# A change to a kernel

A Trainium2 kernel in raw Bass. Each change is traced through the code before it is run; then its result is given, and at the end why.

## The inputs

From the reference program:

~~~python
kernel_name = 'mk_xattn_seq_d1_seqx_r2_432b35'
~~~

The reference program's inputs, by name, type and shape:

~~~text
x: float32 [16, 256, 512]
ctx_1024: float32 [16, 256, 512]
fside_BxSx2_0: float32 [16, 256, 2]
fside_BxS2x2_0: float32 [16, 256, 2]
mask_BxS2_bf1: bool [16, 256]
L0_xattn_q_norm_g: float32 [512]
L0_xattn_q_norm_b: float32 [512]
L0_xattn_kv_norm_g: float32 [512]
L0_xattn_kv_norm_b: float32 [512]
L0_xattn_in_proj_w: float32 [1536, 512]
L0_xattn_in_proj_b: float32 [1536]
L0_xattn_out_proj_w: float32 [512, 512]
L0_xattn_out_proj_b: float32 [512]
L0_xattn_spatial_scale: float32 [16]
L0_xattn_spatial_offset: float32 [16]
L0_xattn_mlp_norm_g: float32 [512]
L0_xattn_mlp_norm_b: float32 [512]
L0_xattn_mlp_w1: float32 [2048, 512]
L0_xattn_mlp_b1: float32 [2048]
L0_xattn_mlp_w2: float32 [512, 2048]
L0_xattn_mlp_b2: float32 [512]
~~~

## The kernel

This version passes the check below. Parts that the changes do not touch are left out, as marked.

~~~python
import itertools
import math
from contextlib import ExitStack
import concourse.bass as bass
from concourse import mybir
F32 = mybir.dt.float32
F16 = mybir.dt.float16
BF16 = mybir.dt.bfloat16
U8 = mybir.dt.uint8
ALU = mybir.AluOpType
ACT = mybir.ActivationFunctionType
AX = mybir.AxisListType
P = 128
LN_EPS = 1e-05
TINY = 1e-20
HI, LO = 0, 1
# ... lines 17 to 25 left out
    def wait_ge(self, sem, value):
        if value > self.reached.get(id(sem), 0):
            self.reached[id(sem)] = value
            self.engine.wait_ge(sem, value)
def due(slot, first, every, count):
    k, rest = divmod(slot - first, every)
    return (k,) if rest == 0 and 0 <= k < count else ()
def build_block(nc, x, ctx, tok_xy, q_xy, mask, w_qkv, w_o, w_1, w_2, cols, b_o, b_2, sp_scale, sp_offset, out, w2_dram):
    B, L, D = x.shape
    T = ctx.shape[1]
    H = sp_scale.shape[1]
    HD = D // H
    FF = w_1.shape[1]
    KT = D // P
    LC, TC = L // P, T // P
    HG, HPG = H // 4, 4
    MT = FF // P
# ... lines 43 to 48 left out
    with es:
        ARENA, ARENA_END = 16512, 229344
        at, top = {}, [ARENA]
        def sb(name, shape, dt, off=None):
            size = mybir.dt.size(dt)
            for n in shape[1:]:
                size *= n
            if off is None:
                off = top[0]
                top[0] += (size + 31) // 32 * 32
                assert top[0] <= ARENA_END, (name, top[0])
            at[name] = off
            return nc.alloc_sbuf_tensor_at(name, shape, dt, offset=off)
        SOFT_RING, NAT_RING, PT_RING, STACK_RING, DIST_RING, X1_RING, U_RING, HID_RING, W2_RING = 6, 4, 9, 2, 2, 6, 2, 2, 3
# ... lines 63 to 84 left out
        w_sec = [sb(f"w_{n}", [P, 2, KT, D], F16) for n in "qkvo"]
        w_1_sb = sb("w_1", [P, 2, KT, FF], F16)
        w_2_sb = sb("w_2", [P, W2_RING, 2, D], F16)
        raw = sb("raw", [P, 4, D], F32)
        x1_n = sb("x1_n", [P, D], F32)
        x_nat = sb("x_nat", [P, 2, 2, D], F16)
        xT = sb("xT", [P, XT_RING, 2, 2 * KT, P], F16)
        w_2_last = sb("w_2_last", [P, CH, 2, D], F16, at["xT"])
        qk_parts = sb("qk_parts", [P, 3, 3, L], F16)
        stack = sb("stack", [P, STACK_RING, HPG, 2, L], F16)
        soft = sb("soft", [P, SOFT_RING, LC, T], F32)
# ... lines 96 to 101 stand in the diff
        attnT = sb("attnT", [P, 2, HG, L], F16)
        x1 = sb("x1", [P, X1_RING, D], F32)
        opening = [at["x1"] + (X1_RING - 1) * D * 4]
        def early(name, shape, dt):
            off = opening[0]
            opening[0] += (math.prod(shape[1:]) * mybir.dt.size(dt) + 31) // 32 * 32
            assert opening[0] <= at["x1"] + X1_RING * D * 4
# ... lines 109 to 150 left out
        ps_qk = bank("ps_qk")
        ps_vo = bank("ps_vo")
        ps_up = [bank("ps_up0"), bank("ps_up1")]
        ps_down = [bank("ps_down0"), bank("ps_down1")]
        def sem(name):
            return es.enter_context(nc.semaphore(name))
        def sems(name, count):
            return [sem(f"{name}{i}") for i in range(count)]
        DMA = 16
        G_Q, B_Q, G_KV, B_KV, B_IN, G_M, B_M, B_1 = 0, 4, 8, 12, 16, 28, 32, 36
        SEC_Q, SEC_K, SEC_V, SEC_O = range(4)
        ITEM, GROUP, BATCH = 1, HPG, H
# ... lines 163 to 179 left out
        LAST_CHUNK = B * N_CHUNKS - 1
        LAST_STEP = N_STEPS - CH
        HALF = D // 2
        FIRST_SLOT, LAST_SLOT = -32, DOWN + N_STEPS + 5
        s_cols, s_small, s_bo, s_b2, s_mask, s_id = [sem(n) for n in ("s_cols", "s_small", "s_bo", "s_b2", "s_mask", "s_id")]
        s_raw, s_st, s_ag, s_ve, s_rs, s_ap = sems("s_raw", 4), sem("s_st"), sem("s_ag"), sem("s_ve"), sem("s_rs"), sem("s_ap")
        s_xhi, s_xlo, s_xt = sem("s_xhi"), sem("s_xlo"), sems("s_xt", 4)
        s_qk, s_qkhi, s_qklo, s_stack = sem("s_qk"), sem("s_qkhi"), sem("s_qklo"), sems("s_stack", STACK_RING)
        s_v, s_vhi, s_vlo = sem("s_v"), sem("s_vhi"), sem("s_vlo")
# ... lines 189 to 192 left out
        s_pt, s_pv, s_ahi, s_alo = sems("s_pt", PT_RING), sem("s_pv"), sem("s_ahi"), sem("s_alo")
        s_res, s_xbo, s_o, s_x1, s_xb2 = sems("s_res", X1_RING), sem("s_xbo"), sem("s_o"), sem("s_x1"), sem("s_xb2")
        s_hst, s_hag, s_hve, s_hrs, s_hap = [sem(n) for n in ("s_hst", "s_hag", "s_hve", "s_hrs", "s_hap")]
        s_hhi, s_hlo, s_ht = sem("s_hhi"), sem("s_hlo"), sems("s_ht", 2)
        s_m1, s_u, s_gelu, s_hidhi, s_hidlo, s_m2, s_out = [
            sem(n) for n in ("s_m1", "s_u", "s_gelu", "s_hidhi", "s_hidlo", "s_m2", "s_out")]
        s_w2, s_store = sems("s_w2_", W2_RING), sems("s_store", X1_RING)
        s_w2l, s_last = sem("s_w2l"), sem("s_last")
        s_w, s_wk, s_wq, s_wc = sems("s_w", 2), sems("s_wk", KT), sems("s_wq", KT), [sems(f"s_wc{i}_", 2) for i in range(C_STAGES)]
        s_colsq, s_colsum, s_tot, s_mix, s_n2, s_pow, s_gs, s_cst = [
            sem(n) for n in ("s_colsq", "s_colsum", "s_tot", "s_mix", "s_n2", "s_pow", "s_gs", "s_cst")]
# ... lines 204 to 209 stand in the diff
        N_W, AT_W1, AT_W2 = 12, 4, 8
        BIAS_K, BIAS_Q, BIAS_V, BIAS_1 = 2, 4, 5, 6
# ... lines 212 to 223 stand in the diff
        def p_unit(run):
            return 1.0 if run < FIRST_RUNS else 1.0 / P_SCALE
        def attended(i):
            return i // HPG + 1 if i < FIRST else FIRST_HG + (i - FIRST) // RUN + 1
        def run_groups(run):
            first = 2 * run % HG
# ... lines 230 to 240 left out
        def n_qk(G, which):
            return 2 * G + which + 1
# ... lines 243 to 255 left out
        def v_ready(b, tt):
            return (s_vhi, n_half(b, tt)) if b < 2 else (s_vlo, n_half(b, tt) - FIRST_TILES)
        vo_uses = []
        for slot in range(FIRST_SLOT, LAST_SLOT):
# ... lines 260 to 262 left out
        def vo_bank(use):
            return ps_pv if use[0] == "o" and use[2] == 0 else ps_vo
        in_vo = [use for use in vo_uses if vo_bank(use) is ps_vo]
# ... lines 266 to 272 stand in the diff
            return v_ready(b, n)
        x_rows = x.rearrange("b (c p) d -> (b c) p d", p=P)
        c_rows = ctx.rearrange("b (c p) d -> (b c) p d", p=P)
        out_rows = out.rearrange("b (c p) d -> (b c) p d", p=P)
        ps_bias = {SEC_K: ps_down[0], SEC_Q: ps_down[1], SEC_V: ps_pv}
        ROWS = 32 * (KT - 1) + 1
        ps_bias_1, ps_tot = ps_up[1], ps_up[0]
        MIX = {0: 0, 1: 1, 2: 0, 4: 2, 5: 2, 6: 2, 7: 2}
        BIASED = (0, 1, 2, 4, 5, 6, 7)
        spread_of = ps_up[1][:, 0:3 * P]
        def gram_of(w):
            return (ps_up[1] if w == AT[SEC_O] else ps_tot)[:, P:2 * P]
        def of_tensor(w):
            return slice(13 + w, 14 + w)
        fill = attnT[:, HI, 0:2, :]
        mask_kept = stack[97:97 + B, 0, 0, 0, :]
        def row_of(sec):
            return row_q if sec == SEC_Q else row_kv
        def bias_rows(bank):
            return bank[0:ROWS, 0:P]
        def bias_turned(bank, c):
            return bank[:, c * P:c * P + ROWS]
        def bias_columns(bank, c):
            return bank[:, c * P:(c + 1) * P].rearrange("p (q r) -> p q r", q=KT)[:, :, 0]
        def pair(which):
            return slice(2 * which, 2 * which + 2)
        def at_tile(slot, steady, *early):
            for b, slots in enumerate(early):
                yield from ((b, n) for n in range(4) if slot == slots[n])
            for n in range(4):
                for b in due(slot, steady[n] + BATCH * len(early), BATCH, B - len(early)):
                    yield b + len(early), n
# ... lines 305 to 310 left out
        def after_first(slot, steady, second):
            if slot == second:
# ... lines 313 to 318 stand in the diff
            return 1 - G % 2
# ... lines 320 to 326 stand in the diff
        def w_src(sec):
            src = w_o if sec == SEC_O else w_qkv[:, sec * D:(sec + 1) * D]
            return src.rearrange("(k p) n -> p k n", p=P)
# ... lines 330 to 359 left out
        def sync_program(engine):
            e, gate = engine, Gate(engine)
            def load_tile(b, n):
                gate.wait_ge(s_xlo, n_tile(b - 1, n))
                e.dma_start(raw[:, n, :], (c_rows if n < 2 else x_rows)[b * 2 + n % 2]).then_inc(s_raw[n], DMA)
            def load_coordinates(b):
                gate.wait_ge(s_sq, 4 * b)
                gate.wait_ge(s_ht[0], DMA * (b - 2))
                e.dma_start(tok_rows[:], tok_xy[b:b + 1].to_broadcast([P, 2, T])).then_inc(s_xy, DMA)
            def stack_copies(G):
                b, ring = G // HG, G % STACK_RING
# ... lines 371 to 384 stand in the diff
                    gate.wait_ge(s_pv, attended(i - PT_RING))
                src = p_nat[:, i % NAT_RING, :, :, :].rearrange("p w c t -> p (w c t)")
                e.dma_start_transpose(pT[:, i % PT_RING, :, :], src).then_inc(s_pt[i % PT_RING], DMA)
            def keep_mask():
                gate.wait_ge(s_mrow, 2)
                e.dma_start(mask_kept, mask_row[:]).then_inc(s_mkept, DMA)
            def x_turn(b, n):
                gate.wait_ge(s_xlo, n_tile(b, n))
                if n < 2:
                    gate.wait_ge(s_qk, n_qk(4 * (b - 2) + 3, 1))
# ... lines 395 to 401 stand in the diff
                gate.wait_ge(s_wlo, n_piece(4, 1))
                if b == 1:
                    for ring in range(2):
                        gate.wait_ge(s_w2st[ring], n_made((MT - 1 - ring) // W2_RING * W2_RING + ring))
                e.dma_start_transpose(hT[:, b % 2, tt, :, :], h_nat[:, tt, :, :].rearrange("p w d -> p (w d)")).then_inc(s_ht[tt], DMA)
            def load_residual(t):
                ring = t % X1_RING
                if t == 0:
                    gate.wait_ge(s_wlo, n_piece(3, 1))
                if t == 2:
                    gate.wait_ge(s_wlo, n_piece(6, KT - 1))
# ... lines 413 to 420 left out
            def load_w2(s):
                ring = s % W2_RING
# ... lines 423 to 453 left out
            def load_small():
                e.dma_start(scale_neg[:], sp_scale.to_broadcast([P, H])).then_inc(s_small, DMA)
                e.dma_start(offset_sb[:], sp_offset.to_broadcast([P, H])).then_inc(s_small, DMA)
                e.dma_start(q_neg[:], q_xy).then_inc(s_small, DMA)
            def load_mask():
                e.dma_start(mask_u8[:], mask).then_inc(s_mask, DMA)
            def load_out_bias():
                e.dma_start(b_o_sb[:], b_o.to_broadcast([P, D])).then_inc(s_bo, DMA)
            def load_mlp_bias():
                e.dma_start(b_2_sb[:], b_2.to_broadcast([P, D])).then_inc(s_b2, DMA)
# ... lines 464 to 469 stand in the diff
                for sec, at_slot in ((SEC_V, -25), (SEC_O, -14)):
                    if slot == at_slot:
# ... lines 472 to 485 stand in the diff
                    p_turn(FIRST + i)
                for b, n in at_tile(slot, (-18, -17, -9, -8), (-27, -26, -20, -19), (5, 6, 8, 9), (14, 15, 23, 24)):
# ... lines 488 to 494 stand in the diff
                if slot == DOWN - 2 + LAST_STEP - MT:
                    load_w2_last()
                for b, n in at_tile(slot, (-33, -32, -21, -20), (-32, -32, -30, -30), (-2, -1, 2, 3), (6, 7, 11, 12)):
# ... lines 498 to 500 left out
                for tt in range(LC):
                    for b in due(slot, 18 + tt, BATCH, B):
                        load_residual(2 * b + tt)
                    for b in due(slot, DOWN + MT + 2 + tt, BATCH, B):
# ... lines 505 to 515 left out
        def tensor_program(engine):
            e, gate = engine, Gate(engine)
            def weight_bias(sec):
# ... lines 519 to 522 left out
                for k in range(KT):
# ... lines 524 to 527 left out
                    for q in range(KT):
                        mm = e.matmul(ps_bias[sec][32 * q:32 * q + 1, 0:P], cols_sb[:, b_ln + k:b_ln + k + 1], w_stage[sec][:, k, q * P:(q + 1) * P],
# ... lines 530 to 535 left out
            def turn_bias_1():
                gate.wait_ge(s_row, ROW_1)
                for c in range(N_CHUNKS):
                    mm = e.transpose(bias_turned(ps_bias_1, c), rows_1[0:ROWS, c * P:(c + 1) * P], ident[0:ROWS, 0:ROWS])
                mm.then_inc(s_bturn)
            def w1_bias(c, k):
                gate.wait_ge(s_wc[STAGE_OF[c]][k // 2], n_staged(c))
                for q in range(KT):
                    mm = e.matmul(ps_bias_1[32 * q:32 * q + 1, c * P:(c + 1) * P], cols_sb[:, B_M + k:B_M + k + 1], staged(c, k)[:, q * P:(q + 1) * P],
                                  start=(k == 0), stop=(k == KT - 1))
                if k == KT - 1:
                    mm.then_inc(s_brow)
            def value_bias_out():
                gate.wait_ge(s_bcol, BIAS_V)
                gate.wait_ge(s_w[1], DMA)
                for k in range(KT):
                    mm = e.matmul(ps_pv[:], bias_v[:, k, :], w_stage[SEC_O][:, k, :], start=(k == 0), stop=(k == KT - 1))
                mm.then_inc(s_brow_o)
            def column_totals():
                gate.wait_ge(s_colsum, 1)
                gate.wait_ge(s_id, ID_ONES)
                e.matmul(ps_tot[:, 0:13], one[:].to_broadcast([P, P]), sums[:, 0:13], start=True, stop=True).then_inc(s_tot)
            def total(w):
                gate.wait_ge(s_mix, 4)
                gate.wait_ge(s_top, 1)
                gate.wait_ge(s_n2, AT[SEC_O] if w == AT_W1 else w)
                gate.wait_ge(s_wh, w + 1 if w != AT[SEC_O] else w + 2)
                factors = (mix_top[:, MIX[w]:MIX[w] + 1] if w in MIX else one[:]).to_broadcast([P, P])
                e.matmul(ps_tot[:, of_tensor(w)], factors, ssq[:, w:w + 1], start=True, stop=True).then_inc(s_tot)
            def mix_spread():
                gate.wait_ge(s_mix, 4)
                gate.wait_ge(s_id, ID_EYE)
                for n in range(3):
                    mm = e.matmul(spread_of[:, n * P:(n + 1) * P], mix[:, n:n + 1].to_broadcast([P, P]), ident[:], start=True, stop=True)
                mm.then_inc(s_spread)
            def landed(w, k):
                if w < 2:
                    gate.wait_ge((s_wk if w == AT[SEC_K] else s_wq)[k], DMA)
                elif w < AT_W1:
                    gate.wait_ge(s_w[w - 2], DMA)
                else:
                    gate.wait_ge(s_wc[STAGE_OF[w - AT_W1]][k // 2], n_staged(w - AT_W1))
            def gram(w):
                if w == AT[SEC_O]:
                    gate.wait_ge(s_top, 1)
                elif w == AT_W1:
                    gate.wait_ge(s_n2, w - 1)
                else:
                    gate.wait_ge(s_n2, w)
                    gate.wait_ge(s_wh, w)
                for k in range(KT):
                    landed(w, k)
                    rows = upper_halves(w, k)
                    for q in range(KT):
                        block = rows[:, q * P:(q + 1) * P]
                        mm = e.matmul(gram_of(w), block, block, start=(k == 0 and q == 0), stop=(k == KT - 1 and q == KT - 1))
                mm.then_inc(s_gram)
            def qk_project():
                for G in range(N_HG):
                    b, hg = divmod(G, HG)
# ... lines 596 to 607 stand in the diff
                                yield
            def vo_project():
                for use in vo_uses:
                    kind, b, tt = use
                    if kind == "v":
                        gate.wait_ge(s_xt[tt], DMA * (b + 1))
                        gate.wait_ge(s_wlo, AT[SEC_V] + 1)
                    else:
                        gate.wait_ge(s_alo, 2 * b + 2)
                        gate.wait_ge(s_wlo, AT[SEC_O] + 1)
                    gate.wait_ge(*vo_empty(use))
                    bank = vo_bank(use)
                    for k in range(KT):
                        for xp, wp in PASSES:
                            first, last = (k, xp, wp) == (0, 0, 0), (k, xp, wp) == (KT - 1,) + PASSES[-1]
                            if kind == "v":
                                mm = e.matmul(bank[:], xT_of(b, 0)[:, tt, xp * KT + k, :],
                                              w_sec[SEC_V][:, wp, k, :], start=first, stop=last)
                            else:
                                mm = e.matmul(bank[:], attnT[:, xp, k, tt * P:(tt + 1) * P],
# ... lines 628 to 631 left out
            def scores(i):
                ring, j = (i // 4) % STACK_RING, i % 4
# ... lines 634 to 636 left out
                for lc in range(LC):
                    mm = e.matmul(ps_s[:, lc * T:(lc + 1) * T], stack[0:97, ring, j, query, lc * P:(lc + 1) * P],
# ... lines 639 to 692 left out
            def mlp_down(s):
# ... lines 694 to 699 left out
                for tt in range(LC):
                    if m == 0:
                        gate.wait_ge(s_out, 2 * (b - 1) + tt + 1)
                    for hp, wp in PASSES:
                        left, first, last = hid[:, chunk % HID_RING, i, hp, tt * P:(tt + 1) * P], (m, hp, wp) == (0,) + PASSES[0], (m, hp, wp) == (MT - 1,) + PASSES[-1]
                        if 2 * b + tt == N_TILES - 1:
                            for part in range(2):
                                mm = e.matmul(last_banks[part][:, 0:HALF], left, w_2_sb[:, s % W2_RING, wp, part * HALF:(part + 1) * HALF], start=first, stop=last)
                        else:
                            mm = e.matmul(ps_down[tt][:], left, w_2_sb[:, s % W2_RING, wp, :], start=first, stop=last)
                mm.then_inc(s_m2)
            def mlp_down_last():
                gate.wait_ge(s_w2l, CH * DMA)
                for bank, tt, at_col in ((ps_down[0][:], 0, slice(0, D)), (last_banks[0][:, 0:HALF], 1, slice(0, HALF)), (last_banks[1][:, 0:HALF], 1, slice(HALF, D))):
                    for i in range(CH):
                        gate.wait_ge(s_hidlo, LAST_CHUNK + 1 + 2 * i // CH)
                        for hp, wp in PASSES:
                            mm = e.matmul(bank, hid[:, LAST_CHUNK % HID_RING, i, hp, tt * P:(tt + 1) * P], w_2_last[:, i, wp, at_col],
# ... lines 718 to 725 left out
            def keep_busy(bank, count):
                gate.wait_ge(s_wlo, AT[SEC_K] + 1)
                for _ in range(count):
                    e.matmul(bank[:], w_sec[SEC_K][:, HI, 0, 0:P], w_sec[SEC_K][:, HI, 0, :], start=True, stop=True)
# ... lines 730 to 732 left out
            qk, vo, vo_ready, o_left = qk_project(), vo_project(), 0, 0
            for slot in range(FIRST_SLOT, LAST_SLOT + 1):
# ... lines 735 to 741 stand in the diff
                    scores(slot + 1)
                for i in due(slot, 3, ITEM, FIRST):
                    turn(i)
                for sec, at_slot in ((SEC_K, -31), (SEC_Q, -29), (SEC_V, -3)):
                    if slot == at_slot:
# ... lines 747 to 804 left out
        def scalar_program(engine):
# ... lines 806 to 842 left out
            def qk_hi(G, which):
# ... lines 844 to 848 left out
                src, hi, _ = qk_of(G, which)
                twice = src.rearrange("p (o l) -> p o l", o=1).to_broadcast([P, 2, L])
                e.activation(hi, twice, ACT.Identity, bias=qk_bias(G, which)).then_inc(s_qkhi)
            def exps(i):
                ring = i % SOFT_RING
# ... lines 854 to 867 left out
                e.activation(pT_whole[:, i % PT_RING, :, :].rearrange("p c l -> p (c l)"), ps_down[i % 2][:], ACT.Copy).then_inc(s_whole)
            def attn_hi(run):
# ... lines 870 to 875 stand in the diff
                gate.wait_ge(s_bias, H * (b - DIST_RING + 1))
                gate.wait_ge(s_d2, b)
# ... lines 878 to 886 left out
            def up_out(s):
# ... lines 888 to 893 left out
                e.activation(u[:, chunk % U_RING, i, :], ps_up[s % 2][:, 0:L], ACT.Identity, scale=up_scale[:, chunk % N_CHUNKS:chunk % N_CHUNKS + 1],
                             bias=bias_1[:, s % MT:s % MT + 1]).then_inc(s_u)
# ... lines 896 to 901 left out
                tile = u[:, LAST_CHUNK % U_RING, half_chunk(part), :]
                e.activation(tile, tile, ACT.Gelu).then_inc(s_gelu)
# ... lines 904 to 909 stand in the diff
                    for G in due(slot, QK_PROJ + 2 * which + 1, GROUP, N_HG):
# ... lines 911 to 915 left out
                for i in due(slot, 4, ITEM, FIRST):
                    whole(i)
                for i in due(slot, 0, ITEM, N_ITEMS):
# ... lines 919 to 931 left out
                for sec, at_slot in ((SEC_K, -24), (SEC_Q, -24), (SEC_V, 0)):
                    if slot == at_slot:
# ... lines 934 to 936 left out
                for sec, at_slot in ((SEC_K, -25), (SEC_Q, -20), (SEC_V, -3)):
                    if slot == at_slot:
                        weight_hi(sec, range(KT))
                for half_of in due(slot, 1, ITEM, 2):
                    weight_hi(SEC_O, range(2 * half_of, 2 * half_of + 2))
# ... lines 942 to 954 stand in the diff
                for part in due(slot, UP + CH * LAST_CHUNK + 2, CH // 2, 2):
# ... lines 956 to 958 left out
        def vector_program(engine):
# ... lines 960 to 963 left out
            def mix_columns():
                gate.wait_ge(s_tot, 1)
                for n, (g, shift) in enumerate(((2, 3), (0, 1), (7, 8))):
                    e.scalar_tensor_tensor(out=mix[:, n:n + 1], in0=ps_tot[:, shift:shift + 1], scalar=1.0 / D, in1=sums[:, g:g + 1],
                                           op0=ALU.mult, op1=ALU.add).then_inc(s_mix)
                e.tensor_scalar(bias_d[:], ps_tot[:, 4:13], 1.0 / D, None, ALU.mult).then_inc(s_mix)
            def mix_largest():
                gate.wait_ge(s_spread, 1)
                e.tensor_reduce(mix_top[:], spread_of.rearrange("p (n q) -> p n q", n=3), AX.X, ALU.max).then_inc(s_top)
            def diagonal(w):
                gate.wait_ge(s_gram, w + 1)
                gate.wait_ge(s_id, ID_EYE)
                gate.wait_ge(s_wh, w)
                e.scalar_tensor_tensor(out=diag_out[:], in0=gram_of(w), scalar=1.0, in1=ident[:], op0=ALU.mult, op1=ALU.mult,
                                       accum_out=ssq[:, w:w + 1]).then_inc(s_wh)
            def square_norm(w):
                gate.wait_ge(s_tot, w + 3 if w == AT[SEC_O] else w + 2)
                mine, square = norm2[:, w:w + 1], ps_tot[:, of_tensor(w)]
                if w in BIASED:
                    bias = {AT[s]: s for s in (SEC_K, SEC_Q, SEC_V)}.get(w, 5 + w - AT_W1)
                    gate.wait_ge(s_mix, 4)
                    e.tensor_scalar(mine, square, bias_d[:, bias:bias + 1], TINY, ALU.add, ALU.max).then_inc(s_n2)
                else:
                    e.tensor_scalar(mine, square, TINY, None, ALU.max).then_inc(s_n2)
# ... lines 988 to 1055 left out
            def bias1_columns():
                gate.wait_ge(s_bturn, ROW_1)
                turned = ps_bias_1[:].rearrange("p (m r) -> p m r", m=MT)[:, :, 0]
                e.tensor_tensor(bias_1[:], turned, cols_sb[:, B_1:B_1 + MT], ALU.add).then_inc(s_bcol)
            def weight_lo(sec, pieces):
                for k in pieces:
                    gate.wait_ge(s_whi, n_hi(AT[sec], k))
                    scale = factor[:, 2:3] if sec == SEC_O else gain[:, sec, k:k + 1]
                    sub = e.scalar_tensor_tensor(out=w_sec[sec][:, LO, k, :], in0=w_stage[sec][:, k, :], scalar=scale,
# ... lines 1065 to 1070 stand in the diff
                if k >= KT // 2:
                    gate.wait_ge(s_brow_o, 1)
                e.scalar_tensor_tensor(out=w_1_sb[:, LO, k, c * D:(c + 1) * D], in0=staged(c, k), scalar=gain_1[:, c, k:k + 1],
                                       in1=w_1_sb[:, HI, k, c * D:(c + 1) * D], op0=ALU.mult, op1=ALU.subtract).then_inc(s_wlo)
            def w2_lo(s):
                c, m = divmod(s, CH)
                gate.wait_ge(s_whi, n_hi(AT_W2, s))
                e.scalar_tensor_tensor(out=w_2_made[s % W2_RING][:, LO, :], in0=staged(N_CHUNKS + c, m), scalar=w_2_scale[:, c:c + 1],
                                       in1=w_2_made[s % W2_RING][:, HI, :], op0=ALU.mult, op1=ALU.subtract).then_inc(s_wlo)
            def masks():
                gate.wait_ge(s_mask, DMA)
                e.tensor_scalar(mask_f32[:], mask_u8[:], 0.0, -3.0e38, ALU.is_equal, ALU.mult).then_inc(s_mrow)
                gate.wait_ge(s_mrow, 1)
                e.tensor_scalar(mask_row[:], mask_f32[:], 3.0e38, None, ALU.mult).then_inc(s_mrow)
            def norm_stats(b, n):
                gate.wait_ge(s_raw[n], DMA * (b + 1))
                gate.wait_ge(s_ag, n_tile(b - 1, n))
                e.bn_stats(stats[:, n, :], raw[:, n, :]).then_inc(s_st)
# ... lines 1089 to 1092 left out
            def norm_eps(b, which):
                gate.wait_ge(s_ag, n_tile(b, 2 * which + 1))
                gate.wait_ge(s_ap, n_tile(b - 1, 2 * which + 1))
                e.tensor_scalar(shift[:, pair(which)], mean_var[:, pair(which), 0], -1.0, None, ALU.mult)
# ... lines 1097 to 1103 stand in the diff
            def v_lo(b, tt):
                hi, lo = [v_parts[:, b % 2, tt, part, :] for part in (HI, LO)]
                gate.wait_ge(s_vhi, n_half(b, tt))
                e.tensor_tensor(lo, ps_vo[:], hi, ALU.subtract).then_inc(s_vlo)
            def qk_lo(G, which):
                gate.wait_ge(s_qkhi, n_qk(G, which))
                src, hi, lo = qk_of(G, which)
                e.scalar_tensor_tensor(out=lo, in0=src, scalar=qk_bias(G, which), in1=hi[:, 0, :], op0=ALU.add, op1=ALU.subtract).then_inc(s_qklo)
            def score_max(i):
                ring = i % SOFT_RING
# ... lines 1114 to 1130 left out
            def p_lo(i):
                nat, ring = i % NAT_RING, i % SOFT_RING
# ... lines 1133 to 1182 left out
            for slot in range(FIRST_SLOT, LAST_SLOT + 1):
# ... lines 1184 to 1201 left out
                for w in range(N_W):
                    if slot == DIAGONAL[w]:
                        diagonal(w)
                    if slot == NORM[w]:
# ... lines 1206 to 1222 stand in the diff
                if slot == 5:
                    bias_out()
# ... lines 1225 to 1229 left out
                for i in due(slot, 3 + FIRST, ITEM, SPLIT):
                    p_lo(FIRST + i)
                for which in range(2):
# ... lines 1233 to 1239 stand in the diff
                        attn_lo(run)
                for chunk in steps_at(slot, UP + CH + 1, CH, LAST_CHUNK):
                    hid_lo(chunk)
                for part in due(slot, UP + CH * LAST_CHUNK + 4, CH // 2, 2):
# ... lines 1244 to 1262 stand in the diff
                        if 0 <= slot < UP:
                            qk_lo(G, which)
# ... lines 1265 to 1271 left out
        def gpsimd_program(engine):
# ... lines 1273 to 1287 left out
            def norm_apply(b, n):
                gate.wait_ge(s_rs, n_pair(b, n // 2))
                e.tensor_scalar(raw[:, n, :], raw[:, n, :], shift[:, n:n + 1], rstd[:, n:n + 1], ALU.add, ALU.mult).then_inc(s_ap)
            def h_apply(b, tt):
                t = 2 * b + tt
                gate.wait_ge(s_hrs, t + 1)
                gate.wait_ge(s_hlo, t)
                gate.wait_ge(s_d2, min(b + 3, B))
# ... lines 1296 to 1306 stand in the diff
                if tt == 1:
                    gate.wait_ge(s_bturn, ROW_Q)
                e.tensor_scalar(h_nat[:, tt, HI, :], x1_n[:], 1.0, 1.0, ALU.mult, ALU.mult).then_inc(s_hhi)
# ... lines 1310 to 1313 left out
            def p_normalise(i):
                ring = i % SOFT_RING
# ... lines 1316 to 1319 left out
            def p_hi(i):
                nat, ring = i % NAT_RING, i % SOFT_RING
# ... lines 1322 to 1363 left out
            gate.wait_ge(s_id, ID_HALF)
            e.memset(fill, 1.0).then_inc(s_id)
            gate.wait_ge(s_id, ID_FILL)
            for ring in range(STACK_RING):
                e.memset(stack[96:97, ring, :, query_side(ring), :], 1.0).then_inc(s_id)
            gate.wait_ge(s_id, ID_STACK)
            e.memset(ident[:], 1.0).then_inc(s_id)
            gate.wait_ge(s_id, ID_EYE - 1)
            e.affine_select(ident[:], ident[:], pattern=[[-1, P]], compare_op=ALU.is_equal, fill=0.0, base=0, channel_multiplier=1).then_inc(s_id)
            for slot in range(FIRST_SLOT, LAST_SLOT + 1):
# ... lines 1374 to 1380 stand in the diff
                for b, n in at_tile(slot, (-27, -24, -16, -15), (-30, -29, -28, -25), (3, 4, 5, 6), (11, 12, 16, 17)):
                    norm_apply(b, n)
                for b, n in at_tile(slot, (-20, -19, -11, -10), (-30, -29, -28, -25), (3, 4, 6, 7), (12, 13, 21, 22)):
# ... lines 1384 to 1386 left out
                for i in due(slot, -2, ITEM, N_ITEMS):
                    bias_tile(i)
                for i in due(slot, 2, ITEM, N_ITEMS):
# ... lines 1390 to 1418 left out
def kernel(**inputs):
# ... lines 1420 to 1424 left out
    B, L, D = x.shape
# ... lines 1426 to 1453 left out
~~~

## The check

Each version is built for the chip and then run in the instruction-level simulator with its race detector on. The run must end, and the outputs must be finite and agree with the reference within bounds. A version can fail by a data race, a semaphore race, a deadlock, NaN or inf, wrong values, a read of memory that it has not written, or a refusal by the build. The simulator fills memory that was never written with NaN and refuses most reads of bytes that still belong to an earlier tile.

## Change 1, to the kernel above

~~~diff
--- before.py
+++ after.py
@@ -96,6 +96,7 @@
         p_nat = sb("p_nat", [P, NAT_RING, 2, LC, T], F16)
         pT = sb("pT", [P, PT_RING, 2 * LC * TC, P], F16)
         v_parts = sb("v_parts", [P, 2, TC, 2, D], F16)
+        x_first = sb("x_first", [P, 2, 2, D], F16, at["pT"])
         pT_whole = sb("pT_whole", [P, PT_RING, TC, L], F32, at["pT"])
         v_whole = sb("v_whole", [P, 2, TC, D], F32, at["v_parts"])
         dist = sb("dist", [P, DIST_RING, LC, T], F32)
@@ -204,6 +205,7 @@
         s_whi, s_wlo, s_w2st, s_invw, s_wh = sem("s_whi"), sem("s_wlo"), sems("s_w2st", W2_RING), sem("s_invw"), sem("s_wh")
         s_mkept, s_tv, s_brow, s_bcol, s_brow_o, s_bo_all = sem("s_mkept"), sem("s_tv"), sem("s_brow"), sem("s_bcol"), sem("s_brow_o"), sem("s_bo_all")
         s_row, s_bturn = sem("s_row"), sem("s_bturn")
+        s_wpart = {1: sem("s_wpart_k"), 0: sem("s_wpart_q")}
         s_gram, s_spread, s_top = sem("s_gram"), sem("s_spread"), sem("s_top")
         ID_ONES, ID_HALF, ID_FILL, ID_STACK, ID_EYE = 1, 3, 4, 6, 8
         AT = {SEC_K: 0, SEC_Q: 1, SEC_V: 2, SEC_O: 3}
@@ -212,12 +214,12 @@
         GS = list(itertools.accumulate((2, 4, 1, 2) + (1, 1, 1, 2) + (1, 1, 1, 1)))
         GS_ALL = GS[-1] + 2
         GAINED_Q = GS[0] + 2
-        CHUNK_AT = ((-6, -4), (-2, 0), (2, 4), (6, 8), (10, 12), (14, 16), (17, 19), (20, 22))
-        GRAM = (-31, -29, -6, -2, -2) + (2, 6, 10, 14, 18, 21, 24)
-        DIAGONAL = (-29, -26, -6, -1, -1) + (3, 7, 11, 15, 19, 22, 25)
-        TOTAL = (-30, -28, -4, -1, -1) + (4, 8, 12, 16, 20, 23, 26)
-        NORM = (-28, -25, -3, 0, 0) + (5, 9, 13, 17, 21, 24, 27)
-        GAIN = (-27, -24, -3, 1, 1) + (6, 10, 14, 18, 22, 25, 28)
+        CHUNK_AT = ((-3, -2), (0, 2), (4, 6), (8, 10), (11, 13), (15, 17), (18, 20), (21, 23))
+        GRAM = (-31, -29, -6, -2, 0, 3, 7, 11, 15, 19, 22, 25)
+        DIAGONAL = (-29, -26, -5, -1, 1, 4, 8, 12, 16, 20, 23, 26)
+        TOTAL = (-30, -28, -4, -1, 1, 5, 9, 13, 17, 21, 24, 27)
+        NORM = (-28, -25, -3, 0, 2, 6, 10, 14, 18, 22, 25, 28)
+        GAIN = (-27, -23, -3, 1, 3, 7, 11, 15, 19, 23, 26, 29)
         ROW_K, ROW_Q, ROW_V, ROW_1 = 1, 2, 3, 4
         def n_piece(n, k):
             return 4 + KT * n + k + 1
@@ -266,7 +268,7 @@
         vo_before = dict(zip(in_vo[1:], in_vo))
         def vo_empty(use):
             if use not in vo_before:
-                return s_vlo, 0
+                return s_qklo, n_qk(0, 1)
             kind, b, n = vo_before[use]
             if kind == "o":
                 return s_x1, n_half(b, n)
@@ -313,6 +315,8 @@
                 yield 1
             for b in due(slot, steady + BATCH, BATCH, B - 2):
                 yield b + 2
+        def x_parts(b, n):
+            return (x_first if b == 0 and n >= 2 else x_nat)[:, n % 2, :, :]
         def xT_of(b, which):
             return xT[:, (2 * b + which) % XT_RING, :, :, :]
         def query_side(G):
@@ -320,7 +324,8 @@
         def qk_of(G, which):
             place = 1 if which else 2 * (G % 2)
             his = slice(1, 3) if which else slice(0, 2)
-            return ps_qk[:, which * L:(which + 1) * L], qk_parts[:, his, place, :], qk_parts[:, 0 if which else 2, place, :]
+            bank = ps_vo[:, 0:L] if (G, which) == (0, 1) else ps_qk[:, which * L:(which + 1) * L]
+            return bank, qk_parts[:, his, place, :], qk_parts[:, 0 if which else 2, place, :]
         def qk_bias(G, which):
             sec = SEC_Q if which else SEC_K
             return bias_qkv[:, sec * KT + G % HG:sec * KT + G % HG + 1]
@@ -371,14 +376,17 @@
                 gate.wait_ge(s_qklo, n_qk(G, 1))
                 gate.wait_ge(s_score, 4 * (G - STACK_RING) + 4)
                 gate.wait_ge(s_id, ID_STACK)
-                for j in range(HPG):
+                for j in range(HPG // 2 if G == 0 else HPG):
                     src = qk_parts[32 * j:32 * j + 32, :, G % 2:G % 2 + 2, :].rearrange("p r w l -> p r (w l)")
                     dst = stack[0:96, ring, j, :, :].rearrange("p w l -> p (w l)")
                     e.dma_start(dst, src).then_inc(s_stack[ring], DMA)
-                if G % HG < STACK_RING:
-                    gate.wait_ge(s_mkept, DMA)
-                    src = mask_kept[b:b + 1, :].rearrange("p (o t) -> p o t", o=1).to_broadcast([1, HPG, T])
-                    e.dma_start(stack[96:97, ring, :, 1 - query_side(G), :], src).then_inc(s_stack[ring], DMA)
+                if b > 0 and G % HG < STACK_RING:
+                    mask_copy(G)
+            def mask_copy(G):
+                b, ring = G // HG, G % STACK_RING
+                gate.wait_ge(s_mkept, DMA)
+                src = mask_kept[b:b + 1, :].rearrange("p (o t) -> p o t", o=1).to_broadcast([1, HPG, T])
+                e.dma_start(stack[96:97, ring, :, 1 - query_side(G), :], src).then_inc(s_stack[ring], DMA)
             def p_turn(i):
                 gate.wait_ge(s_plo, n_split(i))
                 if i >= PT_RING:
@@ -395,7 +403,7 @@
                 else:
                     gate.wait_ge(s_qk, n_qk(4 * (b - 1) + 3, 0))
                     gate.wait_ge(s_v, n_half(b - 1, 1))
-                e.dma_start_transpose(xT_of(b, n // 2)[:, n % 2, :, :], x_nat[:, n % 2, :, :].rearrange("p w d -> p (w d)")).then_inc(s_xt[n], DMA)
+                e.dma_start_transpose(xT_of(b, n // 2)[:, n % 2, :, :], x_parts(b, n).rearrange("p w d -> p (w d)")).then_inc(s_xt[n], DMA)
             def h_turn(b, tt):
                 gate.wait_ge(s_hlo, n_half(b, tt))
                 gate.wait_ge(s_m1, MT * (b - 1))
@@ -464,6 +472,8 @@
             for slot in range(FIRST_SLOT, LAST_SLOT + 1):
                 if slot == -32:
                     e.dma_start(cols_sb[:], cols).then_inc(s_cols, DMA)
+                if slot == -29:
+                    load_mask()
                 for sec, at_slot in ((SEC_K, -31), (SEC_Q, -29)):
                     if slot == at_slot:
                         load_quarters(sec)
@@ -472,14 +482,16 @@
                         load_weight(sec)
                 if slot == -28:
                     load_small()
-                    load_mask()
                     load_coordinates(0)
                 if slot == 0:
                     load_out_bias()
                 if slot == 6:
                     load_mlp_bias()
-                if slot == -4:
+                if slot == -19:
                     keep_mask()
+                if slot == -13:
+                    for ring in range(STACK_RING):
+                        mask_copy(ring)
                 for G in due(slot, QK_PROJ + 4, GROUP, N_HG):
                     stack_copies(G)
                 for i in due(slot, 4 + FIRST, ITEM, SPLIT):
@@ -488,7 +500,7 @@
                     x_turn(b, n)
                 for b, tt in of_batch(slot, behind(H_APPLY, 2)):
                     h_turn(b, tt)
-                for s in due(slot, 20, ITEM, MT):
+                for s in due(slot, 21, ITEM, MT):
                     store_w2(s)
                 for s in due(slot, DOWN - 2, ITEM, LAST_STEP):
                     load_w2(s)
@@ -596,12 +608,18 @@
                     for which, sec in ((0, SEC_K), (1, SEC_Q)):
                         for tt in range(LC):
                             gate.wait_ge(s_xt[2 * which + tt], DMA * (b + 1))
-                        gate.wait_ge(s_qklo, n_qk(G, which) - 1)
-                        gate.wait_ge(s_wlo, AT[sec] + 1)
+                        if (G, which) != (0, 1):
+                            gate.wait_ge(s_qklo, n_qk(G, which) - 1)
+                        if G > 0:
+                            gate.wait_ge(s_wlo, AT[sec] + 1)
                         for k in range(KT):
+                            if G == 0 and k < KT - 1:
+                                gate.wait_ge(s_wpart[sec], k + 1)
+                            elif G == 0:
+                                gate.wait_ge(s_wlo, AT[sec] + 1)
                             for wp, xp in PASSES:
                                 last = (k, wp, xp) == (KT - 1,) + PASSES[-1]
-                                mm = e.matmul(ps_qk[:, which * L:(which + 1) * L], w_sec[sec][:, wp, k, hg * P:(hg + 1) * P],
+                                mm = e.matmul(qk_of(G, which)[0], w_sec[sec][:, wp, k, hg * P:(hg + 1) * P],
                                               xT_of(b, which)[:, :, xp * KT + k, :], start=(k, wp, xp) == (0, 0, 0), stop=last)
                                 if last:
                                     mm.then_inc(s_qk)
@@ -735,7 +753,7 @@
                 if slot == -32:
                     warm(10, ps_down[0], ps_down[1])
                     column_totals()
-                for at_slot, count in ((-30, 1), (-28, 1), (-8, 8), (-6, 6)):
+                for at_slot, count in ((-30, 1), (-28, 1), (-8, 8), (-6, 2)):
                     if slot == at_slot:
                         warm(count, ps_pv)
                 if -1 <= slot < UP:
@@ -870,6 +888,12 @@
                 gate.wait_ge(s_pv, attended(RUN * run + RUN - 1))
                 gate.wait_ge(s_o, n_half(2 * run // HG - 1, 1))
                 e.activation(attnT[:, HI, run_groups(run), :], run_bank(), ACT.Copy, scale=p_unit(run)).then_inc(s_ahi)
+            def stack_rest():
+                gate.wait_ge(s_qklo, n_qk(0, 1))
+                gate.wait_ge(s_id, ID_STACK)
+                for j in range(HPG // 2, HPG):
+                    src = qk_parts[32 * j:32 * j + 32, :, 0:2, :].rearrange("p r w l -> p r (w l)")
+                    e.dma_start(stack[0:96, 0, j, :, :].rearrange("p w l -> p (w l)"), src).then_inc(s_stack[0], DMA)
             def dist_square(b, c):
                 gate.wait_ge(s_xy, DMA * (b + 1))
                 gate.wait_ge(s_cst, 1)
@@ -904,6 +928,8 @@
             for slot in range(FIRST_SLOT, LAST_SLOT + 1):
                 if slot == -32:
                     columns_square()
+                if slot == -3:
+                    stack_rest()
                 for k in due(slot, 2 + FIRST, 2, SPLIT // 2):
                     scaled_sums(FIRST // 2 + k)
                 for which in range(2):
@@ -942,13 +968,13 @@
                 if slot == -6:
                     dist_sqrt(0)
                 for c in range(2):
-                    if slot == -22:
+                    if slot == (-22, -19)[c]:
                         dist_square(0, c)
                     for b in after_first(slot, -1 + c, 7 + c):
                         dist_square(b, c)
-                for step in due(slot, 2, ITEM, MT):
+                for step in due(slot, 3, ITEM, MT):
                     w1_hi(*divmod(step, KT))
-                for s in due(slot, 18, ITEM, MT):
+                for s in due(slot, 19, ITEM, MT):
                     w2_hi(s)
                 for chunk in steps_at(slot, UP + CH - 1, CH, LAST_CHUNK):
                     mlp_gelu(chunk)
@@ -1065,6 +1091,8 @@
                                                  in1=w_sec[sec][:, HI, k, :], op0=ALU.mult, op1=ALU.subtract)
                     if k == KT - 1:
                         sub.then_inc(s_wlo)
+                    elif sec in s_wpart:
+                        sub.then_inc(s_wpart[sec])
             def w1_lo(c, k):
                 gate.wait_ge(s_whi, n_hi(AT_W1 + c, k))
                 gate.wait_ge(s_brow, 3)
@@ -1097,7 +1125,7 @@
                 e.tensor_scalar(var_eps[:, pair(which)], mean_var[:, pair(which), 1], LN_EPS, None, ALU.add).then_inc(s_ve)
             def x_lo(b, n):
                 gate.wait_ge(s_xhi, n_tile(b, n))
-                e.tensor_tensor(x_nat[:, n % 2, LO, :], raw[:, n, :], x_nat[:, n % 2, HI, :], ALU.subtract).then_inc(s_xlo)
+                e.tensor_tensor(x_parts(b, n)[:, LO, :], raw[:, n, :], x_parts(b, n)[:, HI, :], ALU.subtract).then_inc(s_xlo)
             def h_lo(b, tt):
                 gate.wait_ge(s_hhi, n_half(b, tt))
                 e.tensor_tensor(h_nat[:, tt, LO, :], x1_n[:], h_nat[:, tt, HI, :], ALU.subtract).then_inc(s_hlo)
@@ -1206,17 +1234,18 @@
                         square_norm(w)
                     if slot == GAIN[w]:
                         gains(w)
-                if slot == 29:
+                if slot == 30:
                     hidden_norm()
-                if slot == 31:
+                if slot == 32:
                     hidden_scales()
-                if slot == -26:
+                if slot == -27:
                     small_negate()
+                if slot == -25:
+                    masks()
                 if slot == -21:
                     bias_column(SEC_K)
                 if slot == -5:
                     bias_column(SEC_Q)
-                    masks()
                     score_factors()
                 if slot == 3:
                     bias_v_spread()
@@ -1233,7 +1262,7 @@
                     for G in due(slot, QK_PROJ + 2 * which + 1, GROUP, N_HG):
                         if not 0 <= slot < UP:
                             qk_lo(G, which)
-                if slot == -4:
+                if slot == -5:
                     small_scale()
                 for run in due(slot, ATTEND + 1, RUN, N_RUNS):
                     if slot >= UP:
@@ -1244,19 +1273,19 @@
                     hid_lo_last(part)
                 if slot == DOWN + N_STEPS + 1:
                     mlp_out_last()
-                for sec, pieces, at_slot in ((SEC_K, range(1), -26), (SEC_K, range(1, KT), -25), (SEC_Q, range(KT), -20),
+                for sec, pieces, at_slot in ((SEC_K, range(1), -26), (SEC_K, range(1, 2), -24), (SEC_K, range(2, 3), -23), (SEC_K, range(3, KT), -22), (SEC_Q, range(KT), -20),
                                             (SEC_V, range(KT), -3)):
                     if slot == at_slot:
                         weight_lo(sec, pieces)
                 for half_of in due(slot, 1, ITEM, 2):
                     weight_lo(SEC_O, range(2 * half_of, 2 * half_of + 2))
-                for b, n in at_tile(slot, (-19, -18, -10, -9), (-30, -28, -25, -24), (4, 5, 7, 8), (13, 14, 22, 23)):
+                for b, n in at_tile(slot, (-19, -18, -10, -9), (-30, -28, -25, -23), (4, 5, 7, 8), (13, 14, 22, 23)):
                     x_lo(b, n)
                 for b, tt in of_batch(slot, behind(H_APPLY, 1)):
                     h_lo(b, tt)
-                for step in due(slot, 3, ITEM, MT):
+                for step in due(slot, 4, ITEM, MT):
                     w1_lo(*divmod(step, KT))
-                for s in due(slot, 19, ITEM, MT):
+                for s in due(slot, 20, ITEM, MT):
                     w2_lo(s)
                 for which in range(2):
                     for G in due(slot, QK_PROJ + 2 * which + 1, GROUP, N_HG):
@@ -1296,11 +1325,13 @@
                 e.tensor_scalar(x1_n[:], x1[:, t % X1_RING, :], shift[:, 4 + tt:5 + tt], rstd[:, 4 + tt:5 + tt], ALU.add, ALU.mult).then_inc(s_hap)
             def x_hi(b, n):
                 gate.wait_ge(s_ap, n_tile(b, n))
-                if n < 2:
+                if b == 1 and n < 2:
+                    gate.wait_ge(s_xt[n], DMA)
+                elif n < 2:
                     gate.wait_ge(s_xt[n + 2], DMA * b)
-                else:
+                elif b > 0:
                     gate.wait_ge(s_xt[n - 2], DMA * (b + 1))
-                e.tensor_scalar(x_nat[:, n % 2, HI, :], raw[:, n, :], 1.0, 1.0, ALU.mult, ALU.mult).then_inc(s_xhi)
+                e.tensor_scalar(x_parts(b, n)[:, HI, :], raw[:, n, :], 1.0, 1.0, ALU.mult, ALU.mult).then_inc(s_xhi)
             def h_hi(b, tt):
                 gate.wait_ge(s_hap, n_half(b, tt))
                 gate.wait_ge(s_ht[tt], DMA * b)
@@ -1374,7 +1405,7 @@
                 for w in range(AT_W1):
                     if slot == NORM[w]:
                         norm_root(w)
-                if slot == 30:
+                if slot == 31:
                     norm_root(N_W)
                 for b, which in at_pair(slot, (-28, -16), (-30, -28), (3, 5), (11, 16)):
                     norm_rstd(b, which)
~~~

### Trace

1. Hunks in order.
 - `x_first` [P,2,2,D] F16 is laid over `pT`.
 - `s_wpart` adds two semaphores, keys 1 (K) and 0 (Q).
 - `CHUNK_AT`, `GRAM`, `DIAGONAL`, `TOTAL`, `NORM`, `GAIN` are rewritten.
 - `vo_empty` returns `s_qklo, n_qk(0, 1)` for a first use.
 - `x_parts` selects `x_first` for b=0, n>=2; `qk_of` moves (0,1) to `ps_vo`.
 - `stack_copies` issues j=0,1 only for G=0; `mask_copy` is split out; `x_turn` reads `x_parts`.
 - On sync, `load_mask` goes to -29, `keep_mask` to -19, mask copies to -13, `store_w2` to 21.
 - `qk_project` waits per piece on `s_wpart` for G=0; the warm count at -6 becomes 2.
 - ScalarE gains `stack_rest` at -3; `dist_square`, `w1_hi`, `w2_hi` shift.
 - VectorE: `weight_lo` increments `s_wpart`; `x_lo` uses `x_parts`; `masks`, the small ops and the K pieces are rescheduled.
 - GpSimd: `x_hi` gates change; `norm_root(N_W)` goes to 31.

2. `x_first`. Does anything overwrite it before its read ends? Writers are `x_hi` and `x_lo` for (0,2) and (0,3). The last reader is `x_turn`, which waits `s_xlo`. The next visible writer of those bytes is `whole(i)` into `pT_whole`, from slot 4. It follows scores, which follow the stack, which follows `qk_lo(0,1)`, whose matmuls waited `s_xt[2]` and `s_xt[3]`. The `s_xt[2 * which + tt]` gate orders it. Whether an opening-phase buffer also aliases `pT` is in lines left out.

3. `x_hi` gates. For b=0 both halves are first writes. For b=1, n<2, the last reader of `x_nat[:, n]` is `x_turn(0, n)`, and the gate is `s_xt[n] >= 16`. For b=1, n=2, the reader is `x_turn(1,0)`, gate `s_xt[0] >= 32`. For b=2, n=0, the reader is `x_turn(1,2)`, gate `s_xt[2] >= 32`. All match.

4. `s_wpart`. `weight_lo` for K and Q increments it at k=0,1,2 and increments `s_wlo` at k=3. `qk_project` for G=0 waits 1, 2, 3 and then `s_wlo >= 1` (K) or 2 (Q). Each LO piece follows `s_whi`, so HI is covered too. Counts agree.

5. `ps_vo` for (0,1). The first V projection into it waits `s_qklo >= 2`, which is `qk_lo(0,1)`, itself behind `s_qkhi`. Both readers are done before the next PE write. G=1, which=0, still waits `n_qk(1,0) - 1 = 2` for `ps_qk`. The dropped wait for (0,1) protected a bank it no longer writes. This closes, except that some PE lines are left out.

6. Stack. G=0 on ring 0 receives one mask copy, two sync copies and two ScalarE copies: 5 × 16 = 80, as before. The mask writes side `1 - query_side` and the memset writes side `query_side`, so losing the `ID_STACK` gate leaves them disjoint. `stack_rest` waits `s_qklo >= 2` on ScalarE, so `qk_hi(0,1)` at `QK_PROJ + 3` must come earlier on that engine. `QK_PROJ` is in lines left out, so that stays open.

7. The schedule tuples. `GRAM`, `DIAGONAL`, `TOTAL`, `NORM` and `GAIN` each have 12 entries, matching `N_W`. The old lists placed w=3 (`SEC_O`) and w=4 (`AT_W1`) together: GRAM -2,-2; DIAGONAL -1,-1; TOTAL -1,-1; NORM 0,0. The new values separate them:

 | w | GRAM | DIAGONAL | TOTAL | NORM |
 |---|---|---|---|---|
 | 3 | -2 | -1 | -1 | 0 |
 | 4 | 0 | 1 | 1 | 2 |

 Do any waits assume the pair? Two do, and the diff touches neither.
 - `total`: `gate.wait_ge(s_wh, w + 1 if w != AT[SEC_O] else w + 2)`. For w=3 this is 5.
 - `square_norm`: `gate.wait_ge(s_tot, w + 3 if w == AT[SEC_O] else w + 2)`. For w=3 this is 6.

8. Counting `s_wh`. `diagonal(w)` increments it once, after `gate.wait_ge(s_wh, w)`. Diagonals 0 to 3 make it 4, and 5 needs `diagonal(4)`. That waits `s_gram >= 5`, which is `gram(4)`. `GRAM[4] = 0` puts `gram(4)` on PE after `total(3)` at -1. So PE at slot -1 waits for `s_wh` to reach 5, and the value depends on a PE instruction behind that wait. With the old tuples, `gram(4)` was issued at -2 and both diagonals at VectorE slot -1, so 5 was reachable.

9. Does the cycle depend on the PE dispatch lines, which are left out? Test it on VectorE, whose dispatch is printed: `if slot == DIAGONAL[w]: diagonal(w)` and `if slot == NORM[w]`, leading to `square_norm(w)`. Increments of `s_tot`: `column_totals` gives 1, totals 0, 1, 2 give 2, 3, 4, `total(3)` gives 5, `total(4)` gives 6. `square_norm(3)` at slot 0 needs 6, hence `total(4)`. `total(4)` waits `s_wh >= 5`, hence `diagonal(4)`. `diagonal(4)` stands at VectorE slot 1, behind `square_norm(3)`. The cycle closes through VectorE alone, wherever PE issues its totals.

10. Could an unseen increment break it? An extra `s_wh` would upset the chain `s_wh >= w` inside `diagonal`, and an extra `s_tot` before slot 0 would break the exact value `w + 2` used for every w but 3. The visible counts leave no room for one. The Trainium skill's page on debugging hangs names an unsatisfiable set of semaphore waits as a usual cause of a kernel-level hang, which is this shape.

11. Other shifts, briefly. `masks` at -25 waits `s_mask` from the load at -29; `keep_mask` at -19 waits `s_mrow >= 2`; the mask copies at -13 wait `s_mkept`. The order is consistent. `w1_hi` at 3 and `w1_lo` at 4 keep their one-slot gap, as do `w2_hi` at 19 and `w2_lo` at 20. `gains(1)` at -23 precedes `weight_lo` of Q at -20.

12. Weighing. The data moves in steps 2 to 5 close on printed gates. The `QK_PROJ` question in step 6 is only possible. The cycle in steps 8 and 9 holds on every schedule: `square_norm(3)` waits for a sixth total that needs a diagonal queued behind it, and `total(3)` waits for a fifth diagonal whose gram follows it. It is met around slot -1 to 0, before any output exists. The forecast is a deadlock.

Verdict before the run: it deadlocks (chance of passing: 4 in 100).

### Result

The version deadlocked.

~~~text
DeadlockException: Deadlock detected!
simulate(): machine quiescent with 63 timeline(s) still parked — deadlock:
  core 0 I-11800: parked on SemWait { wait: SyncWait { sync_type: semaphore, id: 228, ant_name: Some("s_wh"), wait_mode: sem_ge_imm, wait_value: Some(5), wait_reg: None }, receive_overhead_ns: 29 }
  core 0 I-11819: p
~~~

## Trying a fix

Steps 7 to 9 found it: I-11800 parked on s_wh at 5 is total(3)'s gate; the message is cut at I-11819. The repair must supply separate turns: 4 and 5 for tensor 3, and s_n2 at 4 before gram(4) and total(4) reuse the ps_tot bank.

~~~diff
--- before.py
+++ after.py
@@ -571,6 +571,6 @@
                 gate.wait_ge(s_mix, 4)
                 gate.wait_ge(s_top, 1)
-                gate.wait_ge(s_n2, AT[SEC_O] if w == AT_W1 else w)
-                gate.wait_ge(s_wh, w + 1 if w != AT[SEC_O] else w + 2)
+                gate.wait_ge(s_n2, w)
+                gate.wait_ge(s_wh, w + 1)
                 factors = (mix_top[:, MIX[w]:MIX[w] + 1] if w in MIX else one[:]).to_broadcast([P, P])
                 e.matmul(ps_tot[:, of_tensor(w)], factors, ssq[:, w:w + 1], start=True, stop=True).then_inc(s_tot)
@@ -591,6 +591,4 @@
                 if w == AT[SEC_O]:
                     gate.wait_ge(s_top, 1)
-                elif w == AT_W1:
-                    gate.wait_ge(s_n2, w - 1)
                 else:
                     gate.wait_ge(s_n2, w)
@@ -1004,5 +1002,5 @@
                                        accum_out=ssq[:, w:w + 1]).then_inc(s_wh)
             def square_norm(w):
-                gate.wait_ge(s_tot, w + 3 if w == AT[SEC_O] else w + 2)
+                gate.wait_ge(s_tot, w + 2)
                 mine, square = norm2[:, w:w + 1], ps_tot[:, of_tensor(w)]
                 if w in BIASED:
~~~

total(3) now needs only diagonals 0 to 3, and square_norm(3) the fifth total, so both precede gram(4). The stronger s_n2 gate keeps gram(4) off the ps_tot bank while square_norm(3) reads it. It adds a wait of PE slot 0 on VectorE slot 0, whose order among left-out lines is unseen. Other moved parts of the change, such as the early stack, could still hide a second fault. Chance of passing: 77 in 100.

The patched version passed the check.

The run confirms that the counts of 4 and 5 are reached and that no second fault stops the check; the patched version was not run on a chip. The patch cures the fault and keeps the new slots. Lowering the count in `square_norm(3)` from 6 to 5 takes away the order that kept its read of `ps_tot` after `gram(4)` and `total(4)`. The raised `s_n2` gates put that read before both writes instead. Different columns would not make an overlap safe: the Trainium skill's page on PSUM states that a TensorE write and a VectorE read of one bank and quadrant at the same time collide, whichever columns they use. The raised gates were not tested alone. That I-11800 is `total(3)` is inferred from the code: the message gives an id, the semaphore and the count, but no engine, and `diagonal(5)` also waits for `s_wh` at 5. The forecast names left-out lines as a risk only.

## Why change 1 failed

Each queue issues in order, so an awaited increment has to be reachable without anything queued behind its waiter. Before the change both grams stood at -2 and both diagonals at -1, so the paired counts were reachable ahead of their waiters. A chip would hang too: the same in-order queues would wait on the same counts.

The trace in hindsight. The forecast of a deadlock was right, and steps 7 to 9 decided it. Step 9's VectorE cycle follows from the printed slots, 0 against 1, but the printed part of the message shows only the `s_wh` wait.

Step 7 counts too few waits. Besides its two, `total(4)` waits `s_n2` only at `AT[SEC_O]` and `gram(4)` only at `w - 1`, both 3, which also assumes the pair. Being looser than the plain counts, they have no part in the cycle. Step 12 says that steps 2 to 5 close on printed gates, which is too strong: steps 2 and 5 each leave a point to lines left out.

Step 6 rested on `QK_PROJ`, whose line is left out, and step 2 on an opening-phase layout also left out. The patched version keeps `stack_rest` and `x_first` as they were and passes, so on the simulator both doubts close.

To carry over. When a schedule table separates two steps that used to share slots, recount every wait whose constant assumed the pair, and check that each awaited increment can be reached without any instruction queued behind its waiter. When a count is lowered, check also which reads and writes of a shared bank it used to keep apart.
